# A change to a kernel

A Trainium2 kernel in raw Bass. Each change is traced through the code before it is run; then its result is given, and at the end why.

## The inputs

From the reference program:

~~~python
kernel_name = 'mk_decoder_preln_d1_seqx_r8_2b5d64'
~~~

The reference program's inputs, by name, type and shape:

~~~text
x: float32 [16, 128, 128]
ctx_768: float32 [16, 77, 96]
mask_BxS2_bf1: bool [16, 77]
L0_attn_wk: float32 [128, 128]
L0_attn_wv: float32 [128, 128]
L0_attn_wr: float32 [128, 128]
L0_attn_wo: float32 [128, 128]
L0_attn_time_decay: float32 [128]
L0_attn_time_first: float32 [128]
L0_attn_mix_k: float32 [1, 1, 128]
L0_attn_mix_v: float32 [1, 1, 128]
L0_attn_mix_r: float32 [1, 1, 128]
L0_xattn_Wq: float32 [128, 128]
L0_xattn_Wk: float32 [96, 128]
L0_xattn_Wv: float32 [96, 128]
L0_xattn_Wo: float32 [128, 128]
L0_ffn_Wr: float32 [128, 8]
L0_ffn_br: float32 [8]
L0_ffn_W1: float32 [8, 128, 512]
L0_ffn_b1: float32 [8, 512]
L0_ffn_W2: float32 [8, 512, 128]
L0_ffn_b2: float32 [8, 128]
~~~

## The kernel

This version passes the check below. Parts that the changes do not touch are left out, as marked.

~~~python
from contextlib import ExitStack
import concourse.bass as bass
from concourse import mybir
F32 = mybir.dt.float32
F32R = mybir.dt.float32r
BF16 = mybir.dt.bfloat16
U8 = mybir.dt.uint8
ALU = mybir.AluOpType
ACT = mybir.ActivationFunctionType
AX_X = mybir.AxisListType.X
P = 128
B, T, C = 16, 128, 128
SIZES = (4, 4, 4, 4)
G = len(SIZES)
START = [sum(SIZES[:g]) for g in range(G)]
CHUNKS = (2, 2, 4, 4, 4)
CSTART = [sum(CHUNKS[:c]) for c in range(len(CHUNKS))]
GB = max(SIZES + CHUNKS)
MIX_AT = (0, 16, 32, 64, 96)
ATTEND_AT = (32, 36, 48, 52, 64, 68, 72, 76, 96, 100, 104, 108, 128, 132, 136, 140)
EXPERTS_AT = (68, 100, 132, 164)
N = GB * T
TP = T + 1
NPAD = GB * TP
M, CTX = 77, 96
H, HD = 16, 8
QH = 4
NQ = H // QH
SQ = QH * M
KT = -(-SQ // P)
SP = KT * P
E, F = 8, 512
FT = F // P
NS = E * FT
NEWTON = 6
RAW = 3
HIDS = 4
CTX_RING = 4
PROBS = 4
EPS = 1e-5
THRESH = 1e-9
NEG = -1e38
MASKED = 3.3895313892515355e38
PACK = {}
# ... lines 45 to 49 left out
PACKED = _at
def mixing_steps(g, t):
    n = CHUNKS[g]
    norm = [[("norm", k, g, b) for b in range(n)] for k in range(2)]
    return {
        0: [("stats", 0, g, None)],
        2: norm[0][0:2],
        3: norm[0][2:n],
        4: [("turn", 0, g, None)],
        5: [("key", g)],
        6: [("value", g), ("maximum", g)],
        7: [("receptance", g), ("exponent", g, 0), ("exponent", g, 1)],
        8: [("exponent", g, 2), ("exp", g, 0)],
        9: [("exponent", g, 3), ("exp", g, 1)],
        10: [("weighted", g), ("exp", g, 2)],
        11: [("scan_den", g), ("exp", g, 3)],
        12: [("scan_num", g), ("denominator", g)],
        14: [("numerator", g, 0)],
        16: [("numerator", g, 1)],
        17: [("receive", g)],
        18: [("inverse", g, 0)],
        19: [("inverse", g, 1)],
        20: [("inverse", g, 2)],
        21: [("inverse", g, 3)],
        22: [("rwkv", g)],
        24: [("mixed", g)],
        25: [("stats", 1, g, None)],
        27: norm[1][0:2],
        28: norm[1][2:n],
        29: [("turn", 1, g, None)],
        31: [("query", g)],
    }.get(t, [])
def attention_steps(g, b, t):
    out = []
    if 0 <= t - 5 < NQ:
        out.append(("probs_v", g, NQ * b + t - 5))
    if t == 0:
        out.append(("context", g, b))
    if 0 <= t - 1 < NQ:
        out.append(("scores", g, NQ * b + t - 1))
    if 0 <= t - 3 < NQ:
        out.append(("turn_probs", g, NQ * b + t - 3))
    out += [(*w, b) for w in {10: [("turn_heads", g)], 12: [("attended", g), ("stats", 2, g)],
                              14: [("norm", 2, g)], 15: [("turn", 2, g)]}.get(t, [])]
    if b == SIZES[g] - 1:
        if t == 17:
            out.append(("router", g))
        if 0 <= t - 18 <= NEWTON:
            out.append(("threshold", g, t - 18))
    return out
DOWN_LAG, GATE_LAG = 3, 9
EXPERT_TICKS = NS + GATE_LAG - FT + 1
def expert_steps(g, t):
    out = []
    if 0 <= t - DOWN_LAG < NS:
        out.append(("down", g, t - DOWN_LAG))
    if 0 <= t < NS:
        out.append(("hidden", g, t))
    e, rest = divmod(t - GATE_LAG, FT)
    if rest == 0 and 0 <= e < E:
        out.append(("gated", g, e))
    if t == EXPERT_TICKS - 1:
        out.append(("store", g))
    return out
SPLIT_AT = (9, 13, 15, 17, 19, 21, 23, 29, 31, 34, 38, 42, 46, 50, 54, 58)
ORDER = {k: i for i, k in enumerate(("down", "probs_v", "context", "hidden", "scores", "turn_probs", "others",
                                      "gated", "store"))}
def plan():
    steps = []
    for t in range(EXPERTS_AT[-1] + EXPERT_TICKS):
        tick = [("split", j) for j in range(2 * E) if t == SPLIT_AT[j]]
# ... lines 121 to 128 left out
def build(nc, x, ctxT, mask, pack, wkv96, br, w1, w2, out):
    steps = plan()
    nth = {}
    seen = {}
    for st in steps:
        seen[st[0]] = seen.get(st[0], 0) + 1
        nth[st] = seen[st[0]]
    last_turn, last = {}, None
    for st in steps:
        if st[0] in ("norm", "turn") and st[1] < 2:
# ... lines 139 to 141 left out
    SHARED = ("turn", "key", "value", "receptance", "mixed", "query", "context", "probs_v",
              "turn_heads", "attended", "router", "gated")
    shared = {st: i for i, st in enumerate(s for s in steps if s[0] in SHARED)}
    with ExitStack() as ctx:
        def sb(name, shape, dt=F32):
            return ctx.enter_context(nc.sbuf_tensor(name, shape, dt))
        def ps(name):
            return ctx.enter_context(nc.psum_tensor(name, [P, 512], F32))
        def sem(name):
            return ctx.enter_context(nc.semaphore(name))
        resid = sb("resid", [P, B, C])
# ... lines 153 to 159 left out
        w2_hi = sb("w2_hi", [P, NS * C], F32R)
        w2_lo = sb("w2_lo", [P, NS * C], F32R)
        mask_u8 = sb("mask_u8", [P, B * M], U8)
        mask_bias = sb("mask_bias", [P, B, M], BF16)
        ones_b = sb("ones_b", [P, P], BF16)
        ones_f = sb("ones_f", [1, P])
        half_neg = sb("half_neg", [P, GB])
        mix_c = sb("mix_c", [P, 3])
# ... lines 168 to 174 left out
        rstd = sb("rstd", [P, 3, B])
        xn_mix = sb("xn_mix", [P, max(CHUNKS), C])
        xn_attend = sb("xn_attend", [P, 2, C])
        xT1 = sb("xT1", [P, 2, NPAD])
        xT2 = sb("xT2", [P, N])
        xT3 = sb("xT3", [P, N])
        x_hi = sb("x_hi", [P, 2, N], F32R)
# ... lines 182 to 186 left out
        ex = sb("ex", [P, 4, NPAD])
        den = ex[:, 1, :]
        ev = sb("ev", [P, NPAD])
        ta = sb("ta", [P, N])
        tb = sb("tb", [P, N])
        tc = sb("tc", [P, N])
        qT = sb("qT", [P, 2, N])
        ctx4 = sb("ctx4", [CTX, CTX_RING, SP])
        kbd = sb("kbd", [P, 3, SQ])
        vbd = sb("vbd", [P, 3, KT * H * (HD + 1)])
        smax = sb("smax", [P, 2, QH])
        prob = sb("prob", [P, PROBS, SP])
        probT = sb("probT", [P, 3, SP])
        rsum = sb("rsum", [P, 2, QH])
        heads = sb("heads", [P, 2, C])
# ... lines 202 to 213 left out
        yT = sb("yT", [P, 2, N])
        bank_z = [ps("bank_z0"), ps("bank_z1")]
        bank_y = ps("bank_y")
        bank_s = [ps("bank_s0"), ps("bank_s1")]
# ... lines 218 to 222 left out
        w_hi_ready, w_split = sem("w_hi_ready"), sem("w_split")
        pool_step = sem("pool_step")
        pool_const, dve_const, act_const = sem("pool_const"), sem("dve_const"), sem("act_const")
        dve_step = sem("dve_step")
        stats_ready, rstd_ready, normed = sem("stats_ready"), sem("rstd_ready"), sem("normed")
        full = [sem("full0"), sem("full1")]
        freed = [sem("freed0"), sem("freed1")]
# ... lines 230 to 232 left out
        den_ready, denominator_ready = sem("den_ready"), sem("denominator_ready")
        inverted = sem("inverted")
        mixing_read = sem("mixing_read")
        ctx4_ready, context_ready = sem("ctx4_ready"), sem("context_ready")
        scores_full, scores_read = sem("scores_full"), sem("scores_read")
        exp_ready, probs_turned, probT_ready = sem("exp_ready"), sem("probs_turned"), sem("probT_ready")
        heads_ready = sem("heads_ready")
# ... lines 240 to 242 left out
        y_full, y_ready = sem("y_full"), sem("y_ready")
        stored = sem("stored")
        def part(name):
            return pk[:, PACK[name][0]:PACK[name][1]]
# ... lines 247 to 249 left out
        def now(t):
            return t.rearrange("p (b t) -> p b t", t=TP)[:, :, 1:TP]
        def before(t):
            return t.rearrange("p (b t) -> p b t", t=TP)[:, :, 0:T]
        def pads(t):
            return t.rearrange("p (b t) -> p b t", t=TP)[:, :, 0:1]
        def by_batch(t):
            return t.rearrange("p (b t) -> p b t", t=T)
        def tok(g):
            return SIZES[g] * T
        def ctok(c):
            return CHUNKS[c] * T
        def npad(c):
            return CHUNKS[c] * TP
        def shared_bank(st):
            return bank_m[shared[st] % 2]
        def wait_full(eng, st):
            eng.wait_ge(full[shared[st] % 2], shared[st] // 2 + 1)
        def wait_moved(eng, st):
            eng.wait_ge(freed[shared[st] % 2], shared[st] // 2 + 1)
        def wait_bank(eng, st):
            if shared[st] >= 2:
                eng.wait_ge(freed[shared[st] % 2], shared[st] // 2)
        def fill_done(ins, st):
            ins.then_inc(full[shared[st] % 2], 1)
        def moved(ins, st):
            ins.then_inc(freed[shared[st] % 2], 1)
        def wait_down(eng, i):
            if i % FT == FT - 1:
                eng.wait_ge(y_full, i // FT + 1)
            else:
                eng.wait_ge(hid_used, i // FT * (FT - 1) + i % FT + 1)
        def batches(k, g, b):
            start, size = (START[g], SIZES[g]) if k == 2 else (CSTART[g], CHUNKS[g])
            return range(start, start + size) if b is None else range(start + b, start + b + 1)
        def group_of(i):
            g = max(g for g in range(G) if START[g] <= i)
            return g, i - START[g]
        def chunk_of(i):
            c = max(c for c in range(len(CHUNKS)) if CSTART[c] <= i)
            return c, i - CSTART[c]
        def unit(n):
            g, b = group_of(n // NQ)
            return g, NQ * b + n % NQ
        block = ctx.enter_context(nc.Block())
        @block.sync
        def _(sp):
            sp.dma_start(resid[:, 0:CHUNKS[0], :], x[:, 0:CHUNKS[0], :]).then_inc(x_in[0], 16)
            sp.dma_start(pk[:, :], pack).then_inc(pack_in, 16)
            sp.dma_start(w96[:, :], wkv96).then_inc(ctx_in, 16)
            sp.dma_start(ctx_sb[:, :, :], ctxT).then_inc(ctx_in, 16)
            sp.dma_start(br_sb[:, :], br).then_inc(small_in, 16)
            sp.dma_start(mask_u8[:, :], mask.broadcast_to([P, B * M])).then_inc(small_in, 16)
            for c in range(1, len(CHUNKS)):
                at = slice(CSTART[c], CSTART[c] + CHUNKS[c])
                sp.dma_start(resid[:, at, :], x[:, at, :]).then_inc(x_in[c], 16)
            for j in range(2 * E):
                e, second = divmod(j, 2)
                if j >= RAW:
                    sp.wait_ge(w_split, j - RAW + 1)
                sp.dma_start(w_raw[:, j % RAW, :], (w1, w2)[second][:, e * F:(e + 1) * F]).then_inc(w_in[j], 16)
            for g in range(G):
                wait_moved(sp, ("gated", g, E - 1))
                at = slice(START[g], START[g] + SIZES[g])
                sp.dma_start(out[:, at, :], resid[:, at, :]).then_inc(stored, 16)
            sp.wait_ge(stored, 16 * G)
        @block.gpsimd
        def _(pool):
            chain = [0]
            def link(ins):
                chain[0] += 1
                ins.then_inc(pool_step, 1)
                pool.wait_ge(pool_step, chain[0])
            nc.gpsimd.memset(half_neg[:, :], -0.5)
            nc.gpsimd.memset(ctx4[:, :, SQ:SP], 0.0)
            nc.gpsimd.memset(ones_b[:, :], 1.0)
            nc.gpsimd.memset(ones_f[:, :], 1.0)
            nc.gpsimd.memset(prob[:, :, SQ:SP], 0.0)
            for t, value in ((xT1[:, 0, :], 0.0), (xT1[:, 1, :], 0.0), (ex[:, 0, :], 0.0), (ex[:, 1, :], 0.0),
                             (ev[:, :], 0.0), (k_sb[:, :], NEG)):
                ins = nc.gpsimd.memset(pads(t), value)
            ins.then_inc(pool_const, 1)
            pool.wait_ge(pool_const, 1)
            def split(j):
                e, second = divmod(j, 2)
                at = slice(e * F, (e + 1) * F)
                pool.wait_ge(w_hi_ready, j + 1)
                nc.gpsimd.tensor_tensor((w1_lo, w2_lo)[second][:, at], w_raw[:, j % RAW, :],
                                        (w1_hi, w2_hi)[second][:, at].bitcast(F32), ALU.subtract)\
                    .then_inc(w_split, 1)
            def hidden(st):
                i, n = nth[st] - 1, tok(st[1])
                pool.wait_ge(hid_ready, i + 1)
                if i >= HIDS:
                    wait_down(pool, i - HIDS)
                nc.gpsimd.tensor_tensor(hid_lo[:, i % HIDS, 0:n], hid[:, i % 2, 0:n],
                                        hid_hi[:, i % HIDS, 0:n].bitcast(F32), ALU.subtract).then_inc(hid_split, 1)
            def stats(st):
                _, k, g, b = st
                pool.wait_ge(stats_ready, nth[st])
                at = batches(k, g, b)
                lo, hi = at[0], at[-1] + 1
                v = var_e[:, k, lo:hi]
                link(nc.gpsimd.tensor_scalar(v, mv[:, k, lo:hi, 1], EPS, 1.0, ALU.add, ALU.mult))
                nc.gpsimd.tensor_tensor(rstd[:, k, lo:hi], v, half_neg[:, 0:hi - lo], ALU.pow)\
                    .then_inc(rstd_ready, 1)
            def replicate(i):
                if i == 0:
                    pool.wait_ge(ctx_in, 32)
                if i >= CTX_RING:
                    wait_full(pool, ("context", *group_of(i - CTX_RING)))
                nc.gpsimd.tensor_copy(ctx4[:, i % CTX_RING, 0:SQ].rearrange("p (h m) -> p h m", m=M),
                                      ctx_sb[:, i:i + 1, :].broadcast_to([CTX, QH, M]))\
                    .then_inc(ctx4_ready, 1)
            def exponent1(g):
                n = npad(g)
                pool.wait_ge(maximum_ready, g + 1)
                nc.gpsimd.tensor_tensor(now(ex[:, 1, 0:n]), now(k_sb[:, 0:n]), now(mx[:, 0:n]), ALU.subtract)\
                    .then_inc(exponent1_ready, 1)
# ... lines 369 to 393 left out
                    split(st[1])
                if st[0] == "hidden":
                    hidden(st)
        @block.scalar
        def _(act):
            act.wait_ge(pack_in, 16)
            nc.scalar.activation(decay_w[:, :], cols[:, 0:1], ACT.Exp).then_inc(act_const, 1)
            act.wait_ge(pool_const, 1)
            def split(st):
                j = st[1]
                e, second = divmod(j, 2)
                act.wait_ge(w_in[j], 16)
                nc.scalar.activation((w1_hi, w2_hi)[second][:, e * F:(e + 1) * F], w_raw[:, j % RAW, :], ACT.Copy)\
                    .then_inc(w_hi_ready, 1)
            def turn(st):
                _, k, g, b = st
                wait_full(act, st)
                src = shared_bank(st)
                if k == 0:
                    if g >= 2:
                        wait_full(act, ("receptance", g - 2))
                    moved(nc.scalar.activation(now(xT1[:, g % 2, 0:npad(g)]), by_batch(src[:, 0:ctok(g)]), ACT.Copy),
                          st)
                elif k == 1:
                    if g >= 1:
                        wait_full(act, ("query", g - 1))
                    moved(nc.scalar.activation(xT2[:, 0:ctok(g)], src[:, 0:ctok(g)], ACT.Copy), st)
                else:
# ... lines 422 to 434 left out
            def value(st):
                g = st[1]
                wait_full(act, st)
                moved(nc.scalar.activation(now(v_sb[:, 0:npad(g)]), by_batch(shared_bank(st)[:, 0:ctok(g)]), ACT.Copy), st)
            def receptance(st):
                wait_full(act, st)
                n = ctok(st[1])
                moved(nc.scalar.activation(er[:, 0:n], shared_bank(st)[:, 0:n], ACT.Exp, scale=-1.0), st)
# ... lines 443 to 450 left out
            def query(st):
                g = st[1]
                wait_full(act, st)
                if g >= 2:
                    act.wait_ge(scores_full, NQ * CSTART[g - 1])
                n = ctok(g)
                moved(nc.scalar.activation(qT[:, g % 2, 0:n], shared_bank(st)[:, 0:n], ACT.Copy), st)
            def scores(st):
                u = nth[st] - 1
                act.wait_ge(scores_read, u + 1)
                pr = prob[:, u % PROBS, 0:SQ]
                nc.scalar.activation(pr, pr, ACT.Exp).then_inc(exp_ready, 1)
            def turn_probs(st):
                u = nth[st] - 1
                act.wait_ge(probs_turned, u + 1)
                if u >= 3:
                    wait_full(act, ("probs_v", *unit(u - 3)))
                nc.scalar.activation(probT[:, u % 3, :], bank_p[:, 0:SP], ACT.Copy).then_inc(probT_ready, 1)
# ... lines 469 to 482 left out
            def hidden(st):
                i, s, n = nth[st] - 1, st[2], tok(st[1])
                act.wait_ge(z_full, i + 1)
                if i >= HIDS:
                    wait_down(act, i - HIDS)
                z, bias = bank_z[i % 2][:, 0:n], part("b1")[:, s:s + 1]
                nc.scalar.activation(hid_hi[:, i % HIDS, 0:n], z, ACT.Relu, bias=bias)
                if i >= 2:
                    act.wait_ge(hid_split, i - 1)
                nc.scalar.activation(hid[:, i % 2, 0:n], z, ACT.Relu, bias=bias).then_inc(hid_ready, 1)
            def down(st):
                _, g, s = st
                if s % FT < FT - 1:
                    return
                e = s // FT
                i = E * g + e
                act.wait_ge(y_full, i + 1)
                if i >= 2:
                    wait_full(act, ("gated", (i - 2) // E, (i - 2) % E))
                n = tok(g)
                nc.scalar.activation(yT[:, i % 2, 0:n], bank_y[:, 0:n], ACT.Identity,
                                     bias=part("b2")[:, e:e + 1]).then_inc(y_ready, 1)
            run = {"split": split, "turn": turn, "key": key, "value": value, "receptance": receptance, "exp": exp,
                   "query": query, "scores": scores, "turn_probs": turn_probs, "turn_heads": turn_heads,
                   "router": router, "hidden": hidden, "down": down}
            for st in steps:
                if st[0] in run:
                    run[st[0]](st)
        @block.vector
        def _(dve):
            chain = [0]
            def link(ins):
                chain[0] += 1
                ins.then_inc(dve_step, 1)
                dve.wait_ge(dve_step, chain[0])
            v = nc.vector
            def weights():
                v.memset(decay_row[:, :], 0.0).then_inc(dve_step, 1)
                chain[0] += 1
                dve.wait_ge(pack_in, 16)
                dve.wait_ge(pool_const, 1)
                link(v.tensor_scalar(mix_c[:, :], cols[:, 2:5], -1.0, 1.0, ALU.mult, ALU.add))
                for i, name in enumerate(("wkT", "wvT", "wrT")):
                    v.tensor_scalar(w_now[:, i, :], part(name), cols[:, 2 + i:3 + i], None, ALU.mult)
                    ins = v.tensor_scalar(w_before[:, i, :], part(name), mix_c[:, i:i + 1], None, ALU.mult)
                ins.then_inc(dve_const, 1)
                dve.wait_ge(act_const, 1)
                v.tensor_scalar(now(decay_row[:, :]), now(decay_row[:, :]), decay_w[:, 0:1], None, ALU.subtract)\
                    .then_inc(dve_step, 1)
                v.memset(pads(decay_row[:, :]), NEG).then_inc(dve_step, 1)
                chain[0] += 2
            def consts():
                dve.wait_ge(small_in, 32)
                v.tensor_scalar(mask_bias[:, :, :].rearrange("p b m -> p (b m)"), mask_u8[:, :],
                                -1.0, MASKED, ALU.add, ALU.mult).then_inc(dve_const, 1)
                for i in range(3):
                    v.tensor_copy(vbd[:, i, :].rearrange("p (k d) -> p k d", d=HD + 1)[:, :, HD], part("vmask"))
            def stats(st):
                _, k, g, b = st
                if k == 0:
                    dve.wait_ge(x_in[g], 16)
                for i in batches(k, g, b):
                    ins = v.bn_stats(bn[:, i, :], resid[:, i, :])
                link(ins)
                for i in batches(k, g, b):
                    ins = v.bn_aggr(mv[:, k, i, :], bn[:, i, :])
                ins.then_inc(stats_ready, 1)
                if (k, g) == (0, 0):
                    weights()
# ... lines 552 to 609 left out
            def scan_num(st):
                n = npad(st[1])
                link(v.tensor_tensor_scan(ev[:, 0:n], ex[:, 0, 0:n], ev[:, 0:n], 0.0, ALU.mult, ALU.add))
# ... lines 613 to 639 left out
            def mixed(st):
                g = st[1]
                wait_full(dve, st)
                r = resid[:, CSTART[g]:CSTART[g] + CHUNKS[g], :]
                moved(v.tensor_tensor(r, r, by_batch(shared_bank(st)[:, 0:ctok(g)]), ALU.add), st)
                wait_moved(dve, st)
            def context(st):
                i = nth[st] - 1
                if i == 0:
                    consts()
                wait_full(dve, st)
                if i >= 3:
                    wait_full(dve, ("probs_v", *unit(NQ * (i - 3) + NQ - 1)))
                src = shared_bank(st)
                v.tensor_tensor(kbd[:, i % 3, :].rearrange("p (h m) -> p h m", m=M),
                                src[:, 0:M].rearrange("p (o m) -> p o m", o=1).broadcast_to([P, QH, M]),
                                part("qmask").rearrange("p (h o) -> p h o", o=1).broadcast_to([P, QH, M]),
                                ALU.mult).then_inc(context_ready, 1)
                moved(v.tensor_tensor(
                    vbd[:, i % 3, :].rearrange("p (k d) -> p k d", d=HD + 1)[:, :, 0:HD],
                    src[:, P:P + KT * C].rearrange("p (k d) -> p k d", d=HD),
                    part("vmask").rearrange("p (k o) -> p k o", o=1).broadcast_to([P, KT * H, HD]),
                    ALU.mult), st)
            def scores(st):
                u = nth[st] - 1
                dve.wait_ge(scores_full, u + 1)
                s = bank_s[u % 2][:, 0:SQ].rearrange("p (h m) -> p h m", m=M)
                link(v.tensor_reduce(smax[:, u % 2, :], s, AX_X, ALU.max))
                if u >= PROBS:
                    dve.wait_ge(probs_turned, u - PROBS + 1)
                v.tensor_tensor(prob[:, u % PROBS, 0:SQ].rearrange("p (h m) -> p h m", m=M), s,
                                smax[:, u % 2, :].rearrange("p (h o) -> p h o", o=1).broadcast_to([P, QH, M]),
                                ALU.subtract).then_inc(scores_read, 1)
# ... lines 673 to 691 left out
            def wide(t, n):
                return t.rearrange("p (b o) -> p b o", o=1).broadcast_to([P, n, E])
# ... lines 694 to 715 left out
                    link(v.tensor_tensor(a, a2, wide(iv, n), ALU.mult))
                    v.scalar_tensor_tensor(gates[:, g % 2, 0:n, :], a, THRESH, a, ALU.is_gt, ALU.mult)\
                        .then_inc(gates_ready, 1)
            def gated(st):
                _, g, e = st
                if e == 0:
                    dve.wait_ge(gates_ready, g + 1)
                wait_full(dve, st)
                if e > 0:
                    wait_moved(dve, ("gated", g, e - 1))
                src = shared_bank(st)
                for b in range(SIZES[g]):
                    r = resid[:, START[g] + b, :]
                    ins = v.scalar_tensor_tensor(r, src[:, b * C:(b + 1) * C], gates[:, g % 2, b, e:e + 1], r,
                                                 ALU.mult, ALU.add)
                moved(ins, st)
            run = {"stats": stats, "norm": norm, "turn": turn, "maximum": maximum,
                   "exponent": exponent, "weighted": weighted, "scan_den": scan_den, "scan_num": scan_num,
                   "numerator": numerator, "receive": receive, "inverse": inverse, "rwkv": rwkv_,
                   "threshold": threshold, "mixed": mixed, "context": context, "scores": scores, "probs_v": probs_v,
                   "attended": attended, "router": router, "gated": gated}
            for st in steps:
                if st[0] in run:
                    run[st[0]](st)
        @block.tensor
        def _(pe):
# ... lines 742 to 753 left out
            def project(st, i):
                g = st[1]
                wait_moved(pe, ("turn", 0, g, None))
                wait_bank(pe, st)
                dst, src = by_batch(shared_bank(st)[:, 0:ctok(g)]), xT1[:, g % 2, 0:npad(g)]
                mm(dst, w_now[:, i, :], now(src), start=True, stop=False)
                fill_done(mm(dst, w_before[:, i, :], before(src), start=False, stop=True), st)
            def mixed(st):
                g = st[1]
                pe.wait_ge(rwkv_ready, g + 1)
                wait_bank(pe, st)
                for b in range(CHUNKS[g]):
                    ins = mm(shared_bank(st)[:, b * C:(b + 1) * C], ta[:, b * T:(b + 1) * T], part("woT"),
                             start=True, stop=True)
                fill_done(ins, st)
            def query(st):
                wait_moved(pe, ("turn", 1, st[1], None))
                wait_bank(pe, st)
                n = ctok(st[1])
                fill_done(mm(shared_bank(st)[:, 0:n], part("Wq"), xT2[:, 0:n], start=True, stop=True), st)
            def context(st):
                i = nth[st] - 1
                if i == 0:
                    pe.wait_ge(ctx_in, 32)
                pe.wait_ge(ctx4_ready, i + 1)
                wait_bank(pe, st)
                dst = shared_bank(st)
                mm(dst[:, 0:M], w96[:, 0:C], ctx_sb[:, i, :], start=True, stop=True)
                for k in range(KT):
                    ins = mm(dst[:, P + k * C:P + (k + 1) * C], ctx4[:, i % CTX_RING, k * P:(k + 1) * P],
                             w96[:, C:2 * C], start=True, stop=True)
                fill_done(ins, st)
            def scores(st):
                _, g, u = st
                if u % 2:
                    return
                b, q = u // NQ, u % NQ
                i = START[g] + b
                n = nth[st] - 1
                c, place = chunk_of(i)
                if place == 0 and q == 0:
                    wait_moved(pe, ("query", c))
                if q == 0:
                    pe.wait_ge(context_ready, i + 1)
                if n == 0:
                    pe.wait_ge(dve_const, 2)
                if n >= 2:
                    pe.wait_ge(scores_read, n)
                for j in range(2):
                    rows = slice(32 * (q + j), 32 * (q + j) + 32)
                    mm(bank_s[j][:, 0:SQ], qT[rows, c % 2, place * T:(place + 1) * T], kbd[rows, i % 3, :],
                       start=True, stop=False)
                for j in range(2):
                    row = slice(32 * (q + j), 32 * (q + j) + 1)
                    mm(bank_s[j][:, 0:SQ].rearrange("p (h m) -> p h m", m=M), ones_b[row, :],
                       mask_bias[row, i:i + 1, :].broadcast_to([1, QH, M]),
                       start=False, stop=True).then_inc(scores_full, 1)
            def turn_probs(st):
                n = nth[st] - 1
                pe.wait_ge(exp_ready, n + 1)
                if n >= 1:
                    pe.wait_ge(probT_ready, n)
                for k in range(KT):
                    ins = nc.tensor.transpose(bank_p[:, k * P:(k + 1) * P], prob[:, n % PROBS, k * P:(k + 1) * P],
                                              ident)
                ins.then_inc(probs_turned, 1)
# ... lines 820 to 855 left out
            def hidden(st):
                _, g, s = st
                n = nth[st] - 1
                if s == 0:
                    pe.wait_ge(hi_ready, START[g] + SIZES[g])
                    pe.wait_ge(lo_ready, START[g] + SIZES[g])
                if g == 0 and s % FT == 0:
                    pe.wait_ge(w_split, 2 * (s // FT) + 1)
                if n >= 2:
                    pe.wait_ge(hid_ready, n - 1)
                at = slice(s * P, (s + 1) * P)
                z, hi, lo = bank_z[n % 2][:, 0:tok(g)], x_hi[:, g % 2, 0:tok(g)], x_lo[:, g % 2, 0:tok(g)]
                mm(z, w1_lo[:, at], hi, start=True, stop=False)
                mm(z, w1_hi[:, at], lo, start=False, stop=False)
                mm(z, w1_hi[:, at], hi, start=False, stop=True).then_inc(z_full, 1)
            def down(st):
                _, g, s = st
                n = nth[st] - 1
                if g == 0 and s % FT == 0:
                    pe.wait_ge(w_split, 2 * (s // FT) + 2)
                pe.wait_ge(hid_split, n + 1)
                if s % FT == 0 and n > 0:
                    pe.wait_ge(y_ready, n // FT)
                at = slice(s * C, (s + 1) * C)
                y, hi, lo = bank_y[:, 0:tok(g)], hid_hi[:, n % HIDS, 0:tok(g)], hid_lo[:, n % HIDS, 0:tok(g)]
                mm(y, w2_lo[:, at], hi, start=(s % FT == 0), stop=False)
                mm(y, w2_hi[:, at], hi, start=False, stop=False)
                ins = mm(y, w2_hi[:, at], lo, start=False, stop=(s % FT == FT - 1))
                if s % FT == FT - 1:
                    ins.then_inc(y_full, 1)
                else:
                    ins.then_inc(hid_used, 1)
            def gated(st):
                n = nth[st] - 1
                pe.wait_ge(y_ready, n + 1)
                wait_bank(pe, st)
                for b in range(SIZES[st[1]]):
                    ins = nc.tensor.transpose(shared_bank(st)[:, b * C:(b + 1) * C],
                                              yT[:, n % 2, b * T:(b + 1) * T], ident)
                fill_done(ins, st)
# ... lines 896 to 903 left out
def kernel(x, ctx_768, mask_BxS2_bf1, L0_attn_wk, L0_attn_wv, L0_attn_wr, L0_attn_wo, L0_attn_time_decay,
# ... lines 905 to 912 left out
    qmask = ((c // HD) % QH == h).astype(f32) * f32(HD ** -0.5)
# ... lines 914 to 933 left out
    args = [nc.dram_tensor(n, a.shape, mybir.dt.from_np(a.dtype), kind="ExternalInput").ap()
            for n, a in arrays.items()]
    args.append(nc.dram_tensor("out", (T, B, C), F32, kind="ExternalOutput").ap())
# ... lines 937 to 940 left out
~~~

## The check

Each version is built for the chip and then run in the instruction-level simulator with its race detector on. The run must end, and the outputs must be finite and agree with the reference within bounds. A version can fail by a data race, a semaphore race, a deadlock, NaN or inf, wrong values, a read of memory that it has not written, or a refusal by the build. The simulator fills memory that was never written with NaN and refuses most reads of bytes that still belong to an earlier tile. The race detector takes semaphore waits and drains, with what follows from them, as order. Queue order serves between TensorE's matmuls and transposes, except in the row-tile case below; on another engine it does not order a compute instruction's write after an earlier compute instruction's read, whatever the distance. It also counts as data races, when nothing orders them, two engines on one PSUM bank and 32-partition quadrant, reads included; two matmuls from different row tiles of one tiling mode into one bank and quadrant; and two Pool instructions in which different Q7 cores both read or both write the same 16 partitions, the cores being counted from each operand's start partition. A wait on an engine's compute instruction covers its earlier compute instructions. Most reads of SBUF or PSUM bytes last written under another tensor's name are refused, padding included.

## Change 1, to the kernel above

~~~diff
--- before.py
+++ after.py
@@ -3,7 +3,6 @@
 from concourse import mybir
 F32 = mybir.dt.float32
 F32R = mybir.dt.float32r
-BF16 = mybir.dt.bfloat16
 U8 = mybir.dt.uint8
 ALU = mybir.AluOpType
 ACT = mybir.ActivationFunctionType
@@ -16,6 +15,9 @@
 CHUNKS = (2, 2, 4, 4, 4)
 CSTART = [sum(CHUNKS[:c]) for c in range(len(CHUNKS))]
 GB = max(SIZES + CHUNKS)
+MIX_TICKS = ((0, 2, 3, 4, 5, 6, 7, 8, 9, 10, 11, 12, 14, 16, 17, 18, 19, 20, 21, 22, 24, 25, 27, 28, 29, 31), (0, 2, 3, 4, 5, 6, 7, 8, 9, 10, 11, 12, 14, 16, 17, 18, 19, 20, 21, 22, 24, 25, 27, 28, 29, 31))
+ATTEND_TICKS = (-5, 1, 3, 5, 10, 12, 14, 15, 17, 18)
+Y_VECTOR = 4
 MIX_AT = (0, 16, 32, 64, 96)
 ATTEND_AT = (32, 36, 48, 52, 64, 68, 72, 76, 96, 100, 104, 108, 128, 132, 136, 140)
 EXPERTS_AT = (68, 100, 132, 164)
@@ -33,10 +35,13 @@
 FT = F // P
 NS = E * FT
 NEWTON = 6
-RAW = 3
+RAW = 2
 HIDS = 4
-CTX_RING = 4
-PROBS = 4
+CTX_RING = 3
+PROBS = 3
+HC = QH * HD
+KS = 3 * HC + 1
+KEYS_IN, QUERIES_IN = 16 * (3 * NQ + 1), 16 * 3 * NQ
 EPS = 1e-5
 THRESH = 1e-9
 NEG = -1e38
@@ -50,54 +55,41 @@
 PACKED = _at
 def mixing_steps(g, t):
     n = CHUNKS[g]
+    half = min(n, 2)
     norm = [[("norm", k, g, b) for b in range(n)] for k in range(2)]
-    return {
-        0: [("stats", 0, g, None)],
-        2: norm[0][0:2],
-        3: norm[0][2:n],
-        4: [("turn", 0, g, None)],
-        5: [("key", g)],
-        6: [("value", g), ("maximum", g)],
-        7: [("receptance", g), ("exponent", g, 0), ("exponent", g, 1)],
-        8: [("exponent", g, 2), ("exp", g, 0)],
-        9: [("exponent", g, 3), ("exp", g, 1)],
-        10: [("weighted", g), ("exp", g, 2)],
-        11: [("scan_den", g), ("exp", g, 3)],
-        12: [("scan_num", g), ("denominator", g)],
-        14: [("numerator", g, 0)],
-        16: [("numerator", g, 1)],
-        17: [("receive", g)],
-        18: [("inverse", g, 0)],
-        19: [("inverse", g, 1)],
-        20: [("inverse", g, 2)],
-        21: [("inverse", g, 3)],
-        22: [("rwkv", g)],
-        24: [("mixed", g)],
-        25: [("stats", 1, g, None)],
-        27: norm[1][0:2],
-        28: norm[1][2:n],
-        29: [("turn", 1, g, None)],
-        31: [("query", g)],
-    }.get(t, [])
+    stages = (
+        [("stats", 0, g, None)], norm[0][0:half], norm[0][half:n], [("turn", 0, g, None)], [("key", g)],
+        [("value", g), ("maximum", g)], [("receptance", g), ("exponent", g, 0), ("exponent", g, 1)],
+        [("exponent", g, 2), ("exp", g, 0)], [("exponent", g, 3), ("exp", g, 1)], [("weighted", g), ("exp", g, 2)],
+        [("scan_den", g), ("exp", g, 3)], [("scan_num", g), ("denominator", g)], [("numerator", g, 0)],
+        [("numerator", g, 1)], [("receive", g)], [("inverse", g, 0)], [("inverse", g, 1)], [("inverse", g, 2)],
+        [("inverse", g, 3)], [("rwkv", g)], [("mixed", g)], [("stats", 1, g, None)], norm[1][0:half],
+        norm[1][half:n], [("turn", 1, g, None)], [("query", g)])
+    return [st for at, sts in zip(MIX_TICKS[g > 1], stages) if at == t for st in sts]
 def attention_steps(g, b, t):
     out = []
-    if 0 <= t - 5 < NQ:
-        out.append(("probs_v", g, NQ * b + t - 5))
-    if t == 0:
+    laid, scored, turned, weighed, heads, summed, normed, last, routed, found = ATTEND_TICKS
+    if 0 <= t - weighed < NQ:
+        out.append(("probs_v", g, NQ * b + t - weighed))
+    if t == laid:
         out.append(("context", g, b))
-    if 0 <= t - 1 < NQ:
-        out.append(("scores", g, NQ * b + t - 1))
-    if 0 <= t - 3 < NQ:
-        out.append(("turn_probs", g, NQ * b + t - 3))
-    out += [(*w, b) for w in {10: [("turn_heads", g)], 12: [("attended", g), ("stats", 2, g)],
-                              14: [("norm", 2, g)], 15: [("turn", 2, g)]}.get(t, [])]
+        out.append(("keys", g, b))
+    if 0 <= t - scored < NQ:
+        out.append(("scores", g, NQ * b + t - scored))
+    if 0 <= t - turned < NQ:
+        out.append(("turn_probs", g, NQ * b + t - turned))
+    for tick, steps in ((heads, [("turn_heads", g, b)]), (summed, [("attended", g, b), ("stats", 2, g, b)]),
+                        (normed, [("norm", 2, g, b)]), (last, [("turn", 2, g, b)])):
+        if t == tick:
+            out += steps
     if b == SIZES[g] - 1:
-        if t == 17:
+        if t == routed:
             out.append(("router", g))
-        if 0 <= t - 18 <= NEWTON:
-            out.append(("threshold", g, t - 18))
+        if 0 <= t - found <= NEWTON:
+            out.append(("threshold", g, t - found))
     return out
-DOWN_LAG, GATE_LAG = 3, 9
+DOWN_LAG = 3
+GATE_LAG = 9
 EXPERT_TICKS = NS + GATE_LAG - FT + 1
 def expert_steps(g, t):
     out = []
@@ -160,8 +152,7 @@
         w2_hi = sb("w2_hi", [P, NS * C], F32R)
         w2_lo = sb("w2_lo", [P, NS * C], F32R)
         mask_u8 = sb("mask_u8", [P, B * M], U8)
-        mask_bias = sb("mask_bias", [P, B, M], BF16)
-        ones_b = sb("ones_b", [P, P], BF16)
+        mask_row = sb("mask_row", [P, 2, M], F32R)
         ones_f = sb("ones_f", [1, P])
         half_neg = sb("half_neg", [P, GB])
         mix_c = sb("mix_c", [P, 3])
@@ -175,7 +166,7 @@
         rstd = sb("rstd", [P, 3, B])
         xn_mix = sb("xn_mix", [P, max(CHUNKS), C])
         xn_attend = sb("xn_attend", [P, 2, C])
-        xT1 = sb("xT1", [P, 2, NPAD])
+        xT1 = sb("xT1", [P, NPAD])
         xT2 = sb("xT2", [P, N])
         xT3 = sb("xT3", [P, N])
         x_hi = sb("x_hi", [P, 2, N], F32R)
@@ -190,9 +181,14 @@
         ta = sb("ta", [P, N])
         tb = sb("tb", [P, N])
         tc = sb("tc", [P, N])
-        qT = sb("qT", [P, 2, N])
+        q_hi = sb("q_hi", [P, N], F32R)
+        q_lo = sb("q_lo", [P, N], F32R)
+        q_stack = sb("q_stack", [KS, NQ, N], F32R)
+        k_stack = sb("k_stack", [KS, 2, NQ, SQ], F32R)
         ctx4 = sb("ctx4", [CTX, CTX_RING, SP])
-        kbd = sb("kbd", [P, 3, SQ])
+        kbd = sb("kbd", [P, SQ])
+        k_hi = sb("k_hi", [P, SQ], F32R)
+        k_lo = sb("k_lo", [P, SQ], F32R)
         vbd = sb("vbd", [P, 3, KT * H * (HD + 1)])
         smax = sb("smax", [P, 2, QH])
         prob = sb("prob", [P, PROBS, SP])
@@ -223,6 +219,7 @@
         w_hi_ready, w_split = sem("w_hi_ready"), sem("w_split")
         pool_step = sem("pool_step")
         pool_const, dve_const, act_const = sem("pool_const"), sem("dve_const"), sem("act_const")
+        ones_ready = sem("ones_ready")
         dve_step = sem("dve_step")
         stats_ready, rstd_ready, normed = sem("stats_ready"), sem("rstd_ready"), sem("normed")
         full = [sem("full0"), sem("full1")]
@@ -233,7 +230,9 @@
         den_ready, denominator_ready = sem("den_ready"), sem("denominator_ready")
         inverted = sem("inverted")
         mixing_read = sem("mixing_read")
-        ctx4_ready, context_ready = sem("ctx4_ready"), sem("context_ready")
+        ctx4_ready, kbd_ready = sem("ctx4_ready"), sem("kbd_ready")
+        k_hi_ready, k_lo_ready, k_in = sem("k_hi_ready"), sem("k_lo_ready"), [sem("k_in0"), sem("k_in1")]
+        q_hi_ready, q_in = sem("q_hi_ready"), sem("q_in")
         scores_full, scores_read = sem("scores_full"), sem("scores_read")
         exp_ready, probs_turned, probT_ready = sem("exp_ready"), sem("probs_turned"), sem("probT_ready")
         heads_ready = sem("heads_ready")
@@ -279,6 +278,8 @@
                 eng.wait_ge(y_full, i // FT + 1)
             else:
                 eng.wait_ge(hid_used, i // FT * (FT - 1) + i % FT + 1)
+        def wait_stacked(eng, i):
+            eng.wait_ge(k_in[i % 2], KEYS_IN * (i // 2 + 1))
         def batches(k, g, b):
             start, size = (START[g], SIZES[g]) if k == 2 else (CSTART[g], CHUNKS[g])
             return range(start, start + size) if b is None else range(start + b, start + b + 1)
@@ -303,15 +304,49 @@
             for c in range(1, len(CHUNKS)):
                 at = slice(CSTART[c], CSTART[c] + CHUNKS[c])
                 sp.dma_start(resid[:, at, :], x[:, at, :]).then_inc(x_in[c], 16)
-            for j in range(2 * E):
+            def load(j):
                 e, second = divmod(j, 2)
                 if j >= RAW:
                     sp.wait_ge(w_split, j - RAW + 1)
                 sp.dma_start(w_raw[:, j % RAW, :], (w1, w2)[second][:, e * F:(e + 1) * F]).then_inc(w_in[j], 16)
-            for g in range(G):
-                wait_moved(sp, ("gated", g, E - 1))
-                at = slice(START[g], START[g] + SIZES[g])
-                sp.dma_start(out[:, at, :], resid[:, at, :]).then_inc(stored, 16)
+            for j in range(RAW):
+                load(j)
+            for st in steps:
+                if st[0] == "split" and st[1] + RAW < 2 * E:
+                    load(st[1] + RAW)
+                if st[0] == "keys":
+                    i = nth[st] - 1
+                    dst = k_stack[:, i % 2, :, :].bitcast(F32)
+                    if i >= 2:
+                        sp.wait_ge(scores_full, NQ * (i - 1))
+                    sp.wait_ge(k_hi_ready, i + 1)
+                    for q in range(NQ):
+                        for n in (0, 2):
+                            sp.dma_start(dst[n * HC:(n + 1) * HC, q, :], k_hi[q * HC:(q + 1) * HC, :].bitcast(F32))\
+                                .then_inc(k_in[i % 2], 16)
+                    sp.wait_ge(k_lo_ready, i + 1)
+                    for q in range(NQ):
+                        sp.dma_start(dst[HC:2 * HC, q, :], k_lo[q * HC:(q + 1) * HC, :].bitcast(F32))\
+                            .then_inc(k_in[i % 2], 16)
+                    wait_moved(sp, ("context", st[1], st[2]))
+                    sp.dma_start(dst[3 * HC:KS, :, :].rearrange("p q (h m) -> p (q h) m", m=M),
+                                 mask_row[3 * HC:KS, i % 2:i % 2 + 1, :].bitcast(F32)
+                                 .broadcast_to([1, NQ * QH, M])).then_inc(k_in[i % 2], 16)
+                if st[0] == "query":
+                    c, n = st[1], ctok(st[1])
+                    if c >= 1:
+                        sp.wait_ge(scores_full, NQ * CSTART[c])
+                    sp.wait_ge(q_hi_ready, c + 1)
+                    for k, part_q in ((0, q_hi), (1, q_hi), (2, q_lo)):
+                        if k == 2:
+                            wait_moved(sp, st)
+                        for q in range(NQ):
+                            sp.dma_start(q_stack[k * HC:(k + 1) * HC, q, 0:n].bitcast(F32),
+                                         part_q[q * HC:(q + 1) * HC, 0:n].bitcast(F32)).then_inc(q_in, 16)
+                if st[0] == "gated" and st[2] == E - 1:
+                    wait_moved(sp, st)
+                    at = slice(START[st[1]], START[st[1]] + SIZES[st[1]])
+                    sp.dma_start(out[:, at, :], resid[:, at, :]).then_inc(stored, 16)
             sp.wait_ge(stored, 16 * G)
         @block.gpsimd
         def _(pool):
@@ -322,10 +357,9 @@
                 pool.wait_ge(pool_step, chain[0])
             nc.gpsimd.memset(half_neg[:, :], -0.5)
             nc.gpsimd.memset(ctx4[:, :, SQ:SP], 0.0)
-            nc.gpsimd.memset(ones_b[:, :], 1.0)
             nc.gpsimd.memset(ones_f[:, :], 1.0)
             nc.gpsimd.memset(prob[:, :, SQ:SP], 0.0)
-            for t, value in ((xT1[:, 0, :], 0.0), (xT1[:, 1, :], 0.0), (ex[:, 0, :], 0.0), (ex[:, 1, :], 0.0),
+            for t, value in ((xT1[:, :], 0.0), (ex[:, 0, :], 0.0), (ex[:, 1, :], 0.0),
                              (ev[:, :], 0.0), (k_sb[:, :], NEG)):
                 ins = nc.gpsimd.memset(pads(t), value)
             ins.then_inc(pool_const, 1)
@@ -361,6 +395,13 @@
                 nc.gpsimd.tensor_copy(ctx4[:, i % CTX_RING, 0:SQ].rearrange("p (h m) -> p h m", m=M),
                                       ctx_sb[:, i:i + 1, :].broadcast_to([CTX, QH, M]))\
                     .then_inc(ctx4_ready, 1)
+            def keys(st):
+                i = nth[st] - 1
+                pool.wait_ge(k_hi_ready, i + 1)
+                if i >= 1:
+                    wait_stacked(pool, i - 1)
+                nc.gpsimd.tensor_tensor(k_lo[:, :], kbd[:, :], k_hi[:, :].bitcast(F32), ALU.subtract)\
+                    .then_inc(k_lo_ready, 1)
             def exponent1(g):
                 n = npad(g)
                 pool.wait_ge(maximum_ready, g + 1)
@@ -394,6 +435,8 @@
                     split(st[1])
                 if st[0] == "hidden":
                     hidden(st)
+                if st[0] == "keys":
+                    keys(st)
         @block.scalar
         def _(act):
             act.wait_ge(pack_in, 16)
@@ -410,9 +453,9 @@
                 wait_full(act, st)
                 src = shared_bank(st)
                 if k == 0:
-                    if g >= 2:
-                        wait_full(act, ("receptance", g - 2))
-                    moved(nc.scalar.activation(now(xT1[:, g % 2, 0:npad(g)]), by_batch(src[:, 0:ctok(g)]), ACT.Copy),
+                    if g >= 1:
+                        wait_full(act, ("receptance", g - 1))
+                    moved(nc.scalar.activation(now(xT1[:, 0:npad(g)]), by_batch(src[:, 0:ctok(g)]), ACT.Copy),
                           st)
                 elif k == 1:
                     if g >= 1:
@@ -451,10 +494,16 @@
             def query(st):
                 g = st[1]
                 wait_full(act, st)
-                if g >= 2:
-                    act.wait_ge(scores_full, NQ * CSTART[g - 1])
+                if g >= 1:
+                    act.wait_ge(q_in, QUERIES_IN * g)
                 n = ctok(g)
-                moved(nc.scalar.activation(qT[:, g % 2, 0:n], shared_bank(st)[:, 0:n], ACT.Copy), st)
+                nc.scalar.activation(q_hi[:, 0:n], shared_bank(st)[:, 0:n], ACT.Copy).then_inc(q_hi_ready, 1)
+            def keys(st):
+                i = nth[st] - 1
+                act.wait_ge(kbd_ready, i + 1)
+                if i >= 1:
+                    wait_stacked(act, i - 1)
+                nc.scalar.activation(k_hi[:, :], kbd[:, :], ACT.Copy).then_inc(k_hi_ready, 1)
             def scores(st):
                 u = nth[st] - 1
                 act.wait_ge(scores_read, u + 1)
@@ -492,7 +541,7 @@
                 nc.scalar.activation(hid[:, i % 2, 0:n], z, ACT.Relu, bias=bias).then_inc(hid_ready, 1)
             def down(st):
                 _, g, s = st
-                if s % FT < FT - 1:
+                if s % FT < FT - 1 or g >= Y_VECTOR:
                     return
                 e = s // FT
                 i = E * g + e
@@ -503,8 +552,8 @@
                 nc.scalar.activation(yT[:, i % 2, 0:n], bank_y[:, 0:n], ACT.Identity,
                                      bias=part("b2")[:, e:e + 1]).then_inc(y_ready, 1)
             run = {"split": split, "turn": turn, "key": key, "value": value, "receptance": receptance, "exp": exp,
-                   "query": query, "scores": scores, "turn_probs": turn_probs, "turn_heads": turn_heads,
-                   "router": router, "hidden": hidden, "down": down}
+                   "query": query, "keys": keys, "scores": scores, "turn_probs": turn_probs,
+                   "turn_heads": turn_heads, "router": router, "hidden": hidden, "down": down}
             for st in steps:
                 if st[0] in run:
                     run[st[0]](st)
@@ -516,6 +565,7 @@
                 ins.then_inc(dve_step, 1)
                 dve.wait_ge(dve_step, chain[0])
             v = nc.vector
+            v.memset(q_stack[3 * HC:KS, :, :].bitcast(F32), 1.0).then_inc(ones_ready, 1)
             def weights():
                 v.memset(decay_row[:, :], 0.0).then_inc(dve_step, 1)
                 chain[0] += 1
@@ -533,8 +583,6 @@
                 chain[0] += 2
             def consts():
                 dve.wait_ge(small_in, 32)
-                v.tensor_scalar(mask_bias[:, :, :].rearrange("p b m -> p (b m)"), mask_u8[:, :],
-                                -1.0, MASKED, ALU.add, ALU.mult).then_inc(dve_const, 1)
                 for i in range(3):
                     v.tensor_copy(vbd[:, i, :].rearrange("p (k d) -> p k d", d=HD + 1)[:, :, HD], part("vmask"))
             def stats(st):
@@ -643,18 +691,32 @@
                 r = resid[:, CSTART[g]:CSTART[g] + CHUNKS[g], :]
                 moved(v.tensor_tensor(r, r, by_batch(shared_bank(st)[:, 0:ctok(g)]), ALU.add), st)
                 wait_moved(dve, st)
+            def query(st):
+                g, n = st[1], ctok(st[1])
+                dve.wait_ge(q_hi_ready, g + 1)
+                if g >= 1:
+                    dve.wait_ge(q_in, QUERIES_IN * g)
+                moved(v.tensor_tensor(q_lo[:, 0:n], shared_bank(st)[:, 0:n], q_hi[:, 0:n].bitcast(F32),
+                                      ALU.subtract), st)
             def context(st):
                 i = nth[st] - 1
                 if i == 0:
                     consts()
+                if i >= 2:
+                    wait_stacked(dve, i - 2)
+                row = slice(3 * HC, KS)
+                v.tensor_scalar(mask_row[row, i % 2, :], mask_u8[row, i * M:(i + 1) * M], -1.0, MASKED,
+                                ALU.add, ALU.mult)
                 wait_full(dve, st)
+                if i >= 1:
+                    dve.wait_ge(k_lo_ready, i)
+                src = shared_bank(st)
+                v.tensor_tensor(kbd[:, :].rearrange("p (h m) -> p h m", m=M),
+                                src[:, 0:M].rearrange("p (o m) -> p o m", o=1).broadcast_to([P, QH, M]),
+                                part("qmask").rearrange("p (h o) -> p h o", o=1).broadcast_to([P, QH, M]),
+                                ALU.mult).then_inc(kbd_ready, 1)
                 if i >= 3:
                     wait_full(dve, ("probs_v", *unit(NQ * (i - 3) + NQ - 1)))
-                src = shared_bank(st)
-                v.tensor_tensor(kbd[:, i % 3, :].rearrange("p (h m) -> p h m", m=M),
-                                src[:, 0:M].rearrange("p (o m) -> p o m", o=1).broadcast_to([P, QH, M]),
-                                part("qmask").rearrange("p (h o) -> p h o", o=1).broadcast_to([P, QH, M]),
-                                ALU.mult).then_inc(context_ready, 1)
                 moved(v.tensor_tensor(
                     vbd[:, i % 3, :].rearrange("p (k d) -> p k d", d=HD + 1)[:, :, 0:HD],
                     src[:, P:P + KT * C].rearrange("p (k d) -> p k d", d=HD),
@@ -716,6 +778,18 @@
                     link(v.tensor_tensor(a, a2, wide(iv, n), ALU.mult))
                     v.scalar_tensor_tensor(gates[:, g % 2, 0:n, :], a, THRESH, a, ALU.is_gt, ALU.mult)\
                         .then_inc(gates_ready, 1)
+            def down(st):
+                _, g, s = st
+                if s % FT < FT - 1 or g < Y_VECTOR:
+                    return
+                e = s // FT
+                i = E * g + e
+                dve.wait_ge(y_full, i + 1)
+                if i >= 2:
+                    wait_full(dve, ("gated", (i - 2) // E, (i - 2) % E))
+                n = tok(g)
+                v.tensor_scalar(yT[:, i % 2, 0:n], bank_y[:, 0:n], part("b2")[:, e:e + 1], None, ALU.add)\
+                    .then_inc(y_ready, 1)
             def gated(st):
                 _, g, e = st
                 if e == 0:
@@ -732,8 +806,8 @@
             run = {"stats": stats, "norm": norm, "turn": turn, "maximum": maximum,
                    "exponent": exponent, "weighted": weighted, "scan_den": scan_den, "scan_num": scan_num,
                    "numerator": numerator, "receive": receive, "inverse": inverse, "rwkv": rwkv_,
-                   "threshold": threshold, "mixed": mixed, "context": context, "scores": scores, "probs_v": probs_v,
-                   "attended": attended, "router": router, "gated": gated}
+                   "threshold": threshold, "mixed": mixed, "query": query, "context": context, "scores": scores, "probs_v": probs_v,
+                   "attended": attended, "router": router, "down": down, "gated": gated}
             for st in steps:
                 if st[0] in run:
                     run[st[0]](st)
@@ -755,7 +829,7 @@
                 g = st[1]
                 wait_moved(pe, ("turn", 0, g, None))
                 wait_bank(pe, st)
-                dst, src = by_batch(shared_bank(st)[:, 0:ctok(g)]), xT1[:, g % 2, 0:npad(g)]
+                dst, src = by_batch(shared_bank(st)[:, 0:ctok(g)]), xT1[:, 0:npad(g)]
                 mm(dst, w_now[:, i, :], now(src), start=True, stop=False)
                 fill_done(mm(dst, w_before[:, i, :], before(src), start=False, stop=True), st)
             def mixed(st):
@@ -785,29 +859,19 @@
                 fill_done(ins, st)
             def scores(st):
                 _, g, u = st
-                if u % 2:
-                    return
-                b, q = u // NQ, u % NQ
-                i = START[g] + b
                 n = nth[st] - 1
+                i, q = n // NQ, u % NQ
                 c, place = chunk_of(i)
                 if place == 0 and q == 0:
-                    wait_moved(pe, ("query", c))
+                    pe.wait_ge(q_in, QUERIES_IN * (c + 1))
                 if q == 0:
-                    pe.wait_ge(context_ready, i + 1)
+                    wait_stacked(pe, i)
                 if n == 0:
-                    pe.wait_ge(dve_const, 2)
+                    pe.wait_ge(ones_ready, 1)
                 if n >= 2:
-                    pe.wait_ge(scores_read, n)
-                for j in range(2):
-                    rows = slice(32 * (q + j), 32 * (q + j) + 32)
-                    mm(bank_s[j][:, 0:SQ], qT[rows, c % 2, place * T:(place + 1) * T], kbd[rows, i % 3, :],
-                       start=True, stop=False)
-                for j in range(2):
-                    row = slice(32 * (q + j), 32 * (q + j) + 1)
-                    mm(bank_s[j][:, 0:SQ].rearrange("p (h m) -> p h m", m=M), ones_b[row, :],
-                       mask_bias[row, i:i + 1, :].broadcast_to([1, QH, M]),
-                       start=False, stop=True).then_inc(scores_full, 1)
+                    pe.wait_ge(scores_read, n - 1)
+                mm(bank_s[n % 2][:, 0:SQ], q_stack[:, q, place * T:(place + 1) * T], k_stack[:, i % 2, q, :],
+                   start=True, stop=True).then_inc(scores_full, 1)
             def turn_probs(st):
                 n = nth[st] - 1
                 pe.wait_ge(exp_ready, n + 1)
~~~

### Trace

1. The hunks in order.
   - Constants: BF16 dropped; `MIX_TICKS`, `ATTEND_TICKS`, `Y_VECTOR = 4`; `RAW`, `CTX_RING`, `PROBS` down by one; HC=32, KS=97, KEYS_IN=208, QUERIES_IN=192.
   - Schedules: mixing and attention steps are table driven; context moves to tick -5; new step `keys`.
   - SBUF: `mask_bias`, `ones_b`, `qT` go; `mask_row`, `q_hi`, `q_lo`, `q_stack`, `k_stack`, `k_hi`, `k_lo` come; `xT1` and `kbd` become single buffers.
   - Semaphores: `context_ready` goes; `kbd_ready`, `k_hi_ready`, `k_lo_ready`, `k_in[2]`, `q_hi_ready`, `q_in`, `ones_ready` come.
   - SP: loads follow `split`; stacking DMAs; stores move into the step loop.
   - Pool: `keys`. ACT: `keys`, two-part `query`. DVE: ones memset, `query`, mask row, `down`. PE: one matmul per score unit on `bank_s[n % 2]`.

2. Mixing table. The stages number 26 and so do the ticks. The 14th stage, numerator 0/1 pair ending, sits at 16; receive 17, inverses 18 to 21, rwkv 22, mixed 24, query 31. The placement equals the old dictionary. `ATTEND_TICKS` has ten entries for ten names. How `plan` passes a negative t and sorts `keys` is left out.

3. Space. Removed per partition: 2464+256+2048 (w_raw)+1536 (ctx4)+1536 (prob)+2064 (xT1)+4096 (qT)+2464 (kbd) = 16464 bytes. Added: 616+4096+8192+9856+2464 = 25224. Net growth is 8760 bytes. Several declarations are left out, so no exact total can be formed; a rough sum of known and inferred tensors gives about 200 KB before and 209 KB after, against roughly 212992. It looks tight but inside.

4. Are the stacks the right algebra? SP copies `k_hi` to rows 0-31 and 64-95 (`for n in (0, 2)`), `k_lo` to 32-63, the mask to 96. `q_stack` holds hi, hi, lo, 1.0. The product is hi·hi + hi·lo + lo·hi + mask, dropping only lo·lo. MASKED is representable in bf16, so one product with 1.0 keeps it; the sum stays finite. The error is tiny.

5. DMA counts. Keys: 8+4+1 = 13, times 16 = 208 = KEYS_IN. Queries: 3·4·16 = 192. Both are full counts of everything issued, so early partial completions cannot meet a wait. For `k_in[0]`, batch 2's increments follow `scores_full >= 4`, and PE had passed `wait_stacked(pe, 0)` before those scores. Sharing one semaphore is therefore ordered.

6. Mask DMA shape: source [1,1,77] broadcast to [1,16,77]; destination q stride 308 = 4·77 merges with h. Both sides are bitcast to F32, so no cast falls on a hardware queue. The partition starts are 96 for the DVE operands, input and output alike.

7. Key buffers. `kbd`(i) is written after `dve.wait_ge(k_lo_ready, i)`; Pool's k_lo(i-1) itself waited for `k_hi_ready` i, so both readers are done. `k_hi`(i) waits `wait_stacked(act, i - 1)`; the 13 DMAs include k_lo's, sent after `k_lo_ready`, so Pool's read of k_hi is covered too. `k_lo`(i) waits the same. `mask_row` slot i%2 waits the DMAs of i-2. `k_stack` slot reuse waits `scores_full >= 4(i-1)`, every matmul of batch i-2.

8. Does the mask DMA see its row? `wait_moved(sp, ("context", ...))` is on a DVE instruction later than the mask write, and covers it. The vbd copies are covered too, since PE's `wait_stacked` follows that DMA. That also replaces the removed `context_ready` and `dve_const` 2 waits in `scores`. Whether the omitted PE lines name `context_ready` cannot be seen.

9. Query buffers. ACT writes q_hi, then DVE reads the same PSUM bank after `q_hi_ready`, so there is no bank collision. Only DVE increments freed, after ACT's read. For g>=1 both wait `q_in >= 192g`; those DMAs include q_lo's, sent after DVE's move, which covers DVE's read of q_hi. `q_stack` is overwritten after `scores_full >= 4·CSTART[c]`, all earlier chunks. Row 96 is written once by the DVE memset; PE waits `ones_ready`. Freed increments now come from another engine, but each follows a fill that waited for the previous one.

10. Can SP's in-order stream deadlock? Keys fall at ATTEND-5: 27,31,43,47,59,63,67,71,91,...,135. Queries: 31,47,63,95,127. Query 1 (47) needs 8 scores, done in ticks 33-40; query 2 (63) needs 16, ticks up to 56; query 3 (95) needs 32, up to 80; query 4 (127) needs 48, up to 112. All their keys precede.

11. Keys 6 at tick 67 needs `scores_full >= 20`, reached by scores at tick 68. Is that a cycle? SP merely blocks. Score tick 68 needs keys 4 (59), query 2 (63) and DVE reads. ACT at 67 needs `wait_stacked(5)`, DMAs issued at 63; DVE at 67 needs stacked(4). Neither needs keys 6. ACT's first wait on stacked(6) is keys 7 at tick 71, after 68. Keys 10 at 99 against scores at 97-100 repeats this, and keys 14 at 131 against 129-132. No cycle forms. The last batch, 15, at 135 needs batch 13's scores (133-136), and ACT at 135 needs stacked(14), which needs ticks up to 132.

12. Weight loads. `load(st[1] + RAW)` after `split` j waits `w_split >= j+1`; Pool's split j follows ACT's via `w_hi_ready`, so slot j%2 is free. w_in[j] was started two splits earlier. The last load, 15, follows split 13 at tick 50. Stores wait on gated at tick 105 and later; no earlier keys sit behind them in a cycle.

13. Rings. PE's unit n waits `scores_read >= n-1`, so unit n-2 in the same bank is read. Contraction 97 starts at partition 0, so no row tiles meet. prob slot u%3 waits `probs_turned >= u-2`; that turn falls at tick t-1 of the score's own tick t, so it is earlier. ctx4's ring waits context i-3 full; the calls to `replicate` are left out.

14. xT1: turn 0 of g waits receptance g-1 full, later on PE than key and value. Pads are zeroed once over 516 columns and `now` skips them.

15. `down` on DVE returns always, as g < 4; ACT keeps all of them.

16. Nothing printed yields a fault. The riskiest access is the k_stack overwrite by DMA, closed by `sp.wait_ge(scores_full, NQ * (i - 1))`. Remaining doubt lies in space, in builder handling of the F32R stacks, and in the omitted lines. The forecast is a pass.

Verdict before the run: it passes the check (chance of passing: 80 in 100).

### Result

The version deadlocked.

~~~text
DeadlockException: Deadlock detected!
simulate(): machine quiescent with 20 timeline(s) still parked — deadlock:
  Core 0: ACT waits for DVE, DVE waits for PE, PE waits for ACT.
  Core 0: ACT is stuck at I-1372 (Activation, kernel.py:511): scores_read (Sem158) is 22 and must be >= 23. DVE I-3010 (TensorTensor, kernel.py:732) would add 1, but comes 3 instructions after I-3005, where DVE is stuck; 41 more instructions would add to it.
  Core 0: DVE is stuck at I-3005 (TensorTensor, kernel.py:720): full1 (Sem136) is 32 and must be >= 33. PE I-4790 (Matmult, kernel.py:895) would add 1, but comes 2 instructions after I-4788, where PE is stuck; 66 more instructions would add to it.
  Core 0: PE is stuck at I-4788 (Matmult, kernel.py:895): freed1 (Sem138) is 31 and must be >= 32. ACT I-1468 (Activation, kernel.py:523) would add 1, but comes 57 instructions after I-1372, where ACT is stu
~~~

## Trying a fix

DVE is stuck at the `vbd` write in `context` for batch 7, on full1 >= 33. Counting shared steps makes this number 65: `probs_v` unit 19, batch 4's last. `ATTEND_TICKS` lays context 7 at 76-5=71, but unit 19 comes at 72. Unit 19's matmul needs freed1 >= 32, the move of number 63, which is context 7: DVE's own stuck instruction. The cut message names a later ACT adder instead; ACT merely waits for score 22, behind context 7 on DVE. Change 1's -5 set this off. Batches 11 (103 against 104) and 15 (135 against 136) repeat it. A repair must put context i at or after batch i-3's last `probs_v`. At -4 they share a tick, and `ORDER` puts `probs_v` first. A deeper `vbd` would likely need left-out PE lines edited.

~~~diff
--- before.py
+++ after.py
@@ -17,5 +17,5 @@
 GB = max(SIZES + CHUNKS)
 MIX_TICKS = ((0, 2, 3, 4, 5, 6, 7, 8, 9, 10, 11, 12, 14, 16, 17, 18, 19, 20, 21, 22, 24, 25, 27, 28, 29, 31), (0, 2, 3, 4, 5, 6, 7, 8, 9, 10, 11, 12, 14, 16, 17, 18, 19, 20, 21, 22, 24, 25, 27, 28, 29, 31))
-ATTEND_TICKS = (-5, 1, 3, 5, 10, 12, 14, 15, 17, 18)
+ATTEND_TICKS = (-4, 1, 3, 5, 10, 12, 14, 15, 17, 18)
 Y_VECTOR = 4
 MIX_AT = (0, 16, 32, 64, 96)
~~~

Contexts 7, 11 and 15 move to ticks 72, 104 and 136, each behind the `probs_v` it awaits. Keys 7 then asks for 24 scores at tick 72, whose scores likely sort first. Keys still precede their batch's scores by five ticks, and the ring depths and byte totals do not change. The risk is a later race or wrong value that the deadlock hid, or a left-out line tied to the old tick; a pass is likely. Chance of passing: 84 in 100.

The patched version passed the check.

The pass confirms that a lead of four ticks ends the deadlock; that number alone changed, and the patched version was not run on a chip. This cures the fault: PE now fills the awaited `probs_v` before DVE reaches the wait. That `plan` sorts a tick by `ORDER` is inferred, since the rest of `plan` is left out. It gives up one tick of the context's lead. "A repair must put context i" there is too strong: by the printed waits, a fourth `vbd` slot, if other buffers shrank to make space for it, would let context 7 wait on batch 3 instead, due at tick 60. "Batches 11 (103 against 104) and 15 (135 against 136) repeat it" goes too far for batch 15. A `receptance` at ticks 71 and 103 puts contexts 7 and 11 two shared steps before the `probs_v` they await, on the same bank. No shared step stands between context 15 and unit 51, so these two use different banks, and only the reversed order repeats.

## Why change 1 failed

Each engine runs one stream in plan order. A wait on a step that the plan puts later deadlocks when that step in turn needs what only the waiting instruction, or one queued behind it, can give; here unit 19 needed the bank that context 7 still held. `context` ends with a wait on the `probs_v` that last read its `vbd` slot. Before the change, contexts lay at tick 0, and context 7 came at 76, after 72. Semaphore waits that can never be met would hang a chip too (not run); the Trainium skill's page on debugging hangs lists unsatisfiable waits as a cause.

The trace in hindsight. No step visited DVE's wait on `probs_v` in `context`. Step 7 closed `kbd`, `k_hi`, `k_lo`, `mask_row` and `k_stack`, but not `vbd[:, i % 3, :]`. Step 1 recorded "context moves to tick -5", yet steps 10 and 11 tested that move only against SP's stream, the stacks and the scores. Step 11's "No cycle forms" was therefore too wide, and step 16 built a pass on it: its "Nothing printed yields a fault" was false.

The printed tables were enough. Contexts at start-5 for batches 3 to 7 are 47, 59, 63, 67, 71; the last `probs_v` of batches 0 to 4 are at 40, 44, 56, 60, 72. The first four pairs hold and the fifth is reversed by one tick. The removed and added bytes of step 3, the DMA counts of step 5 and the tick lists of step 10 recount correctly, and the patched version passed without touching what they cover, apart from the keys' ticks.

To carry over. When a schedule change moves a producer earlier, compare its new tick with that of every step its ring-reuse waits name, for all batches. Where such a step now comes later, check whether it needs anything that the moved step holds, such as a shared bank, or that is queued behind it on its engine.
